# A change to a kernel

A Trainium2 kernel in raw Bass. Each change is traced through the code before it is run; then its result is given, and at the end why.

## The inputs

From the reference program:

~~~python
kernel_name = 'mk_audio_tower_d1_tok_audfeat768_r4_405c2b'
~~~

The reference program's inputs, by name, type and shape:

~~~text
x: float32 [4, 1024, 192]
L0_tok_w_dw: float32 [192, 1, 7]
L0_tok_b_dw: float32 [192]
L0_tok_w_pw: float32 [192, 192, 1]
L0_tok_b_pw: float32 [192]
L0_tok_gamma: float32 [192]
L0_tok_beta: float32 [192]
L0_attn_Wq: float32 [192, 192]
L0_attn_Wk: float32 [192, 192]
L0_attn_Wv: float32 [192, 192]
L0_attn_Wo: float32 [192, 192]
L0_ffn_Wg: float32 [192, 8]
L0_ffn_bg: float32 [8]
L0_ffn_W1: float32 [8, 192, 768]
L0_ffn_b1: float32 [8, 768]
L0_ffn_W2: float32 [8, 768, 192]
L0_ffn_b2: float32 [8, 192]
L0_ffn_Wv: float32 [192]
L0_ffn_bv: float32 []
L0_ffn_Wm: float32 [192]
L0_ffn_bm: float32 []
L0_ffn_Wo: float32 [2, 192]
L0_ffn_bo: float32 [192]
L0_ffn_bk_scale: float32 []
~~~

## The kernel

This version passes the check below. Parts that the changes do not touch are left out, as marked.

~~~python
from contextlib import ExitStack
import concourse.bass as bass
from concourse import mybir
P = 128
F32 = mybir.dt.float32
I32 = mybir.dt.int32
BF16 = mybir.dt.bfloat16
ALU = mybir.AluOpType
ACT = mybir.ActivationFunctionType
AX = mybir.AxisListType.X
B, S, D = 4, 1024, 192
DC = D // 2
TAPS = 7
HALO = TAPS // 2
N = S // 2
NT = N // P
TT = B * NT
NC = D // 2 + 1
NS = D // 2 - 1
HEADS, HD = 12, 16
QUAD = 32
HG = HEADS // 4
PARTS = 3
Q_PART = (0, 0, 0, 1, 1, 1, 2, 2)
K_PART = (0, 1, 2, 0, 1, 2, 0, 1)
PAIRS = HEADS // 2
E, HID = 8, 768
HC = HID // P
SLOT_TILES = TT + E - 1
KEEP = int(N * (1.0 - 0.6))
LCH = 32
CH = N // LCH
GR = 4
SL = LCH // GR
LEVELS = CH.bit_length() - 1
GROUP_SCALE = 2.0 ** -7
ROW = D + 2
EPS_LN = 1e-5
EPS_ATTN = 2e-12
V_MAX, CLAMP = 3.0, 10.0
MAGIC = float(0x5F3759DF)
RSQRT_ROUNDS = 3
class Steps:
    def __init__(self, eng, sem):
        self.eng, self.sem, self.count = eng, sem, 0
    def mark(self, ins):
        ins.then_inc(self.sem, 1)
        self.count += 1
        return ins
    def settle(self, but=0):
        self.eng.wait_ge(self.sem, self.count - but)
    def then(self, ins):
        self.mark(ins)
        self.settle()
def ahead(eng, sem, value):
    if not (isinstance(value, int) and value <= 0):
        eng.wait_ge(sem, value)
def build(nc, t):
    with ExitStack() as ctx:
        def sb(name, shape, dt=F32):
            return ctx.enter_context(nc.sbuf_tensor(name, shape, dt))
        def sem(name):
            return ctx.enter_context(nc.semaphore(name))
        ring = [ctx.enter_context(nc.psum_tensor(f"ring{i}", [P, 2, 512], F32)) for i in range(2)]
        att = [ctx.enter_context(nc.psum_tensor(f"att{i}", [P, 512], F32)) for i in range(HG)]
        misc = ctx.enter_context(nc.psum_tensor("misc", [P, 512], F32))
        ring4 = [r[:, :, :].rearrange("p a (b n) -> p (a b) n", b=2) for r in ring]
        wdw = sb("wdw", [DC, 2, TAPS])
        vec2 = sb("vec2", [DC, 2, 2])
# ... lines 70 to 76 left out
        wo = sb("wo", [P, HG, D])
        ident = sb("ident", [P, P])
        tri = sb("tri", [P, P])
        tri_strict = sb("tri_strict", [P, P])
        pick = sb("pick", [P, 4])
        steps = sb("steps", [P, NT - 1, NT])
        ones = sb("ones", [P, P])
        epscol = sb("epscol", [P, 1])
        rev = sb("rev", [P, E])
        thr = sb("thr", [P, TT])
        tidx = sb("tidx", [1, SLOT_TILES + 1])
        wgm = sb("wgm", [DC + 1, 2, E + 1])
        w1a = sb("w1a", [DC, E * HID])
        w2 = sb("w2", [P, E * HC * D])
        cos_n = w2[:, 0:NT * N].rearrange("p (i n) -> p i n", n=N)
        sin_n = w2[:, NT * N:2 * NT * N].rearrange("p (i n) -> p i n", n=N)
        at = 2 * NT * N
        xin = w2[0:DC, at:at + 2 * (S + 2 * HALO)].rearrange("p (c n) -> p c n", c=2)
        at += 2 * (S + 2 * HALO)
        assert at <= E * HC * D
        w1b_area = sb("w1b", [P, E * HID])
        w1b = w1b_area[0:DC + 1, :]
        stacks = w1b_area[:].bitcast(BF16).rearrange("p (s h n) -> p s h n", s=2, h=HEADS)
        q_stack, k_stack = stacks[:, 0, :, :], stacks[:, 1, :, :]
        idle = sb("idle", [P, 2 * P], BF16)
        wvrow = sb("wvrow", [P, D])
        bvcol = sb("bvcol", [P, 1])
        wof = sb("wof", [DC, D])
        scale3 = sb("scale3", [DC, 1])
        wide = sb("wide", [P, 2 * S])
        conv = wide[0:DC, :].rearrange("p (c n) -> p c n", c=2)
        pooled = sb("pooled", [DC, 2, N])
        gh = sb("gh", [P, NT, D])
        y = sb("y", [P, NT, D])
        taps = y[:].rearrange("p t d -> p (t d)")[0:DC, 0:TAPS * DC].rearrange("p (k c) -> p k c", k=TAPS)
        xn = sb("xn", [P, NT, D])
        xnT = sb("xnT", [DC + 1, 2, N])
        x2T = sb("x2T", [DC + 1, 2, N])
        q_area = sb("q_area", [DC + 1, 2 * HID])
        k_area = sb("k_area", [DC + 1, 2 * HID])
        assert PARTS * N <= 2 * HID
        q_parts, k_parts = ([area[0:DC, i * N:i * N + N].bitcast(BF16).rearrange("p (c n) -> p c n", c=2)
                             for i in range(PARTS)] for area in (q_area, k_area))
        rest = x2T[0:DC, :, :]
        va = sb("va", [P, NT, HEADS, QUAD])
        probs = sb("probs", [P, 4 * 2 * N])
        prob = probs[:].rearrange("p (a h n) -> p a h n", a=4, h=2)
        rden_wide = probs[:, 0:HG * NT * P].rearrange("p (g h c) -> p g h c", h=4, c=QUAD)
        pbias = sb("pbias", [P, HG * NT])
        oT = sb("oT", [P, HG, N])
        rden = sb("rden", [P, HG * NT, 4])
        h_all = sb("h_all", [P, TT, D])
        x2_all = sb("x2_all", [P, TT, ROW])
        stats = sb("stats", [P, NT, 6])
        mv = sb("mv", [P, NT, 2])
# ... lines 132 to 143 left out
        et = sb("et", [P, 6, E])
        pos = sb("pos", [P, TT])
        pos_i = sb("pos_i", [P, TT], I32)
        te = sb("te", [1, SLOT_TILES + 1])
        te_i = sb("te_i", [1, SLOT_TILES + 1], I32)
        mask = sb("mask", [P, TT])
        mask_t = sb("mask_t", [TT, P])
        score_t = sb("score_t", [TT, P])
        token_row = sb("token_row", [P, TT])
        xs = [probs[:, ROW * i:ROW * i + ROW] for i in range(2)]
        at = 2 * ROW
        ys = [probs[:, at + (D + 1) * i:at + (D + 1) * (1 + i)] for i in range(2)]
        at += 2 * (D + 1)
        hT = [probs[:, at + HID * i:at + HID * (i + 1)].rearrange("p (c n) -> p c n", n=P)
              for i in range(2)]
        w1_tile = [area[:].rearrange("p (k n) -> p k n", k=2) for area in (q_area, k_area)]
        meta = sb("meta", [P, SLOT_TILES, 2])
        target = [sb(f"target{i}", [P, 1], I32) for i in range(2)]
        b2 = oT[:].rearrange("p g n -> p (g n)")
        junk2 = gh[:].rearrange("p a b -> p (a b)")[:, 0:N]
        junk = y[:].rearrange("p a b -> p (a b)")[:, 0:N]
        xsT = [sb(f"xsT{i}", [DC + 1, 2, P]) for i in range(2)]
        v2 = sb("v2", [P, LCH])
        v_raw = sb("v_raw", [P, LCH])
        vv = sb("vv", [P, GR, SL, 2])
        neg_pos = sb("neg_pos", [P, 2])
        qq = sb("qq", [P, SL + 2, GR, 2, 2])
        qv = sb("qv", [P, GR, 2, 2])
        gm = sb("gm", [P, GR, 4, 4])
        gp = sb("gp", [P, GR, 4, 4])
        lm = [sb(f"lm{i}", [P, 4, 4]) for i in range(2)]
# ... lines 175 to 189 left out
        def dram(name, shape, dt=F32):
            return nc.dram_tensor(name, shape, dt, kind="Internal").ap()
        part_dram = [dram(f"{n}_parts", (PARTS, HD, HEADS, N), BF16) for n in "qk"]
        xs_dram = dram("tokens_by_expert", (SLOT_TILES * P, ROW))
        ffn_dram = dram("ffn_by_token", (B * N + SLOT_TILES * P, D + 1))
        v_lanes = ffn_dram[0:B * N, D:D + 1].rearrange("(c l) one -> c (l one)", l=LCH)
# ... lines 196 to 239 left out
        ones_rows = sem("bias_rows_ready")
# ... lines 241 to 250 left out
        s_sc_out, s_sc_in = sem("scores_stored"), sem("scores_spread")
        s_w1a, s_w1b, s_w2 = sem("w1a_loaded"), sem("w1b_loaded"), sem("w2_loaded")
        s_xs = [sem(f"slots_loaded{i}") for i in range(2)]
        xst_done, xst_copied = sem("slots_transposed"), sem("slots_t_copied")
        up_done, gelu_done = sem("up_done"), sem("gelu_done")
        s_meta, target_ready = sem("meta_loaded"), sem("targets_ready")
        dn_done, ys_copied = sem("down_done"), sem("expert_out_copied")
        w1_fetched = sem("w1_fetched")
        ys_ready, vc_ready = sem("expert_out_weighted"), sem("v_col_ready")
        s_ys = [sem(f"expert_out_stored{i}") for i in range(2)]
# ... lines 261 to 266 left out
        frac_ready, flip_done = sem("fraction_ready"), sem("backward_fraction_flipped")
        feat_ready, s_f3, f3_ones = sem("features_ready"), sem("features_spread"), sem("f3_ones")
        ft_done, out_ready = sem("feature_rows_done"), sem("output_ready")
        block = ctx.enter_context(nc.Block())
        CONV = [(wdw, "w_dw"), (vec2, "vec2"), (ident, "ident")]
        FRONT = [(wpw, "w_pw"), (dft_c, "dft_c"), (cos_n, "cos_n"), (sin_n, "sin_n")]
        ATTN = [(gamma, "gamma"), (beta, "beta"), (wq, "wq"), (wk, "wk"), (wv, "wv"),
                (tri, "tri"), (pick, "pick"), (steps, "steps"), (ones, "ones"), (epscol, "epscol")]
        MOE = [(tri_strict, "tri_strict"), (rev, "rev"), (thr, "thr"), (tidx, "tidx"), (wgm, "wgm"),
               (wvrow, "wvrow"), (bvcol, "bvcol"), (wof, "wof"), (scale3, "scale3"), (token_row, "token_row")]
        TILE_PAIRS = (SLOT_TILES - 1) // 2
        LAST_PAIR = TILE_PAIRS - 1
        assert SLOT_TILES % 2 == 1
        FIRST_SCATTERS = TT // 2 + TT // 4
        WARM_PROJECT, WARM_EXPERTS, WARM_FEATURES = 100, 32, 18
        POOL_BATCHES = B - 1
        def order(front, project, attend):
            front(0)
            project(0)
            front(1)
            attend(0)
            project(1)
            for b in range(1, B):
                if b + 1 < B:
                    front(b + 1)
                attend(b)
                if b + 1 < B:
                    project(b + 1)
        @block.sync
        def _(sp):
            def load(dst, name, s):
                sp.dma_start(dst if isinstance(dst, bass.AP) else dst[:], t[name]).then_inc(s, 16)
            def load_x(b):
                if b > 0:
                    sp.wait_ge(tap_sums_done, 1)
                    sp.wait_ge(conv_done, 2 * b)
                sp.dma_start(xin[:, :, HALO:HALO + S], t["x"][b]).then_inc(s_x, 16)
# ... lines 304 to 314 left out
            def front(b):
                if 0 < b < B - 1:
                    load_x(b + 1)
# ... lines 318 to 343 left out
            def attend(b):
                pass
            sp.dma_start(xs_dram, t["empty_rows"]).then_inc(s_fill, 16)
            for dst, name in MOE:
                load(dst, name, s_wm)
            sp.dma_start(w1a[:], t["w1a"]).then_inc(s_w1a, 16)
            order(front, project, attend)
            sp.wait_ge(row_done, B)
            sp.wait_ge(conv_done, 2 * B)
            sp.dma_start(w2[:], t["w2"]).then_inc(s_w2, 16)
            sp.wait_ge(s_done, 24 * B)
            for rows in (slice(0, DC), slice(DC, DC + 1)):
                sp.dma_start(w1b[rows, :], t["w1b"][rows, :]).then_inc(s_w1b, 16)
            sp.wait_ge(wo_done, B)
            sp.dma_start(b2, t["b2"].to_broadcast([P, E * D])).then_inc(s_w2, 16)
            sp.wait_ge(xt_done, B)
            load(scan_tab, "scan_tab", s_scan)
            sp.wait_ge(st_copied, 1)
            sp.dma_start(sc_dram.rearrange("(t n) -> t n", n=P), score_t[:]).then_inc(s_sc_out, 16)
            sp.wait_ge(s_sc_out, 16)
            sp.wait_ge(conv_done, 2 * B)
            sp.wait_ge(pw_done, 2 * B)
            sp.dma_start(wide[:], sc_dram[None, :].to_broadcast([P, B * N])).then_inc(s_sc_in, 16)
            sp.wait_ge(s_scatter[0], 16 * FIRST_SCATTERS)
            sp.wait_ge(s_scatter[1], 16 * (TT - FIRST_SCATTERS))
            def load_slots(i, slot):
                sp.dma_start(xs[slot], xs_dram[bass.ds(i * P, P), :]).then_inc(s_xs[slot], 16)
            def load_pair(i):
                for value, slot in ((2 * i, 1), (2 * i + 1, 0)):
                    ahead(sp, xst_done, value)
                    load_slots(value + 1, slot)
            load_slots(0, 0)
            sp.dma_start(meta[:], xs_dram[:, D:ROW].rearrange("(t p) k -> p t k", p=P)).then_inc(s_meta, 16)
            load_pair(0)
            with sp.Fori(1, TILE_PAIRS) as i:
                load_pair(i)
# ... lines 380 to 382 left out
            sp.wait_ge(s_ys[1], 16 * TILE_PAIRS)
            sp.dma_start(v_raw[0:B * CH, :], v_lanes, allow_slow_non_contiguous=True).then_inc(s_lane, 16)
            sp.wait_ge(t2_done, B)
            for b in range(B):
# ... lines 387 to 399 left out
        def _(pool):
# ... lines 401 to 407 left out
            def front(b):
                pass
            def project(b):
                pass
            def attend(b):
                if b == 0:
                    pool.wait_ge(s_wa, 16 * len(ATTN))
                for n in range(24 if b < POOL_BATCHES else 0):
                    pool.wait_ge(sq_done, 24 * b + n + 1)
                    diag = prob[:, n % 4, :, 0:P]
                    nc.gpsimd.tensor_tensor(diag, diag, tri[:, None, :].to_broadcast([P, 2, P]),
                                            ALU.mult).then_inc(p_ready, 1)
# ... lines 420 to 429 left out
            nc.gpsimd.memset(f3[0:3, :], 1.0).then_inc(f3_ones, 1)
            def store_slots(i, slot):
                pool.wait_ge(target_ready, i + 1)
                pool.wait_ge(vc_ready, i + 1)
                nc.gpsimd.indirect_dma_start(ffn_dram, bass.IndirectOffsetOnAxis(target[slot][:], 0),
                                             ys[slot], None).then_inc(s_ys[slot], 16)
            for i in range(SLOT_TILES):
                store_slots(i, i % 2)
# ... lines 438 to 443 left out
        def _(act):
            def front(b):
                for half in range(2):
                    act.wait_ge(col_done, 2 * b + half + 1)
                    if b > 0:
                        act.wait_ge(row_done, b)
                    nc.scalar.activation(gh[:, 2 * half:2 * half + 2, :], ring[0][:, half, :].rearrange(
                        "p (i n) -> p i n", i=2)[:, :, 0:D], ACT.Copy).then_inc(gh_copied, 1)
                act.wait_ge(row_done, b + 1)
                if b > 0:
                    act.wait_ge(xn_ready, b)
                nc.scalar.activation(y[:, :, 0:NC], ring4[1][:, :, 0:NC], ACT.Copy).then_inc(a_copied, 1)
            def attend(b):
                for n in range(24):
                    j = n // PAIRS
                    act.wait_ge(s_done, 24 * b + n + 1)
                    if n == 0 and b > 0:
                        act.wait_ge(den_spread, 3 * b)
                    if n >= 4 or b > 0:
                        act.wait_ge(av_done, 24 * b + n - 3)
                    w = N - P * j
                    nc.scalar.activation(prob[:, n % 4, :, 0:w], ring[n % 2][:, :, 0:w], ACT.Square,
                                         bias=ones[:, 0:1], scale=0.25).then_inc(sq_done, 1)
            def sums(b):
                for g in range(HG):
# ... lines 469 to 476 left out
                    for i in range(NT):
                        nc.scalar.activation(oT[:, g, P * i:P * i + P], att[g][:, P * i:P * i + P],
                                             ACT.Identity,
                                             bias=pbias[:, g * NT + i:g * NT + i + 1]).then_inc(ot_copied, 1)
            def project(b):
                act.wait_ge(xt_done, b + 1)
                if b > 0:
                    act.wait_ge(v_done, b)
                nc.scalar.activation(xnT[0:DC, :, :], ring[0][0:DC, :, :], ACT.Copy).then_inc(xt_copied, 1)
                if b > 0:
                    sums(b - 1)
                for s, part, ready1, ready2, rest_ready, r, out in (
# ... lines 489 to 491 left out
                    if b > 0:
                        act.wait_ge(out, 16 * 2 * PARTS * b)
                    nc.scalar.activation(part[0][:], ring[r][0:DC, :, :], ACT.Copy).then_inc(ready1, 1)
                    if r == 0:
                        act.wait_ge(v_done, b + 1)
# ... lines 497 to 508 left out
                nc.scalar.activation(pbias[:], misc[:, 0:HG * NT], ACT.Identity,
                                     bias=epscol[:, 0:1]).then_inc(pre_copied, 1)
            act.wait_ge(s_wc, 16 * len(CONV))
            act.wait_ge(tap_sums_done, 1)
            nc.scalar.activation(conv[:, 1, S // 2:], att[0][0:DC, :], ACT.Identity,
                                 bias=vec2[:, 0, 1:2]).then_inc(tap_sums_copied, 1)
            act.wait_ge(s_wa, 16 * len(ATTN))
            order(front, project, attend)
            sums(B - 1)
            act.wait_ge(t2_done, 1)
            for c in range(2):
                nc.scalar.activation(xnT[0:DC, c, :], att[c][0:DC, :], ACT.Copy).then_inc(t2_first_copied, 1)
            for b in range(1, B):
                act.wait_ge(t2_done, b + 1)
                if b >= 2:
                    act.wait_ge(lg_done, b - 1)
                nc.scalar.activation((xnT, x2T)[b % 2][0:DC, :, :], ring[b % 2][0:DC, :, :],
                                     ACT.Copy).then_inc(t2_copied, 1)
            act.wait_ge(nd_ready, 1)
            nc.scalar.activation(ex[:], ex[:], ACT.Exp).then_inc(ex_ready, 1)
            nc.scalar.activation(score[:], lg[:, :, E], ACT.Sigmoid).then_inc(sc_ready, 1)
            def copy_slots(i, slot):
                act.wait_ge(xst_done, i + 1)
                ahead(act, up_done, i - 1)
                nc.scalar.activation(xsT[slot][0:DC, :, :],
                                     att[slot][0:DC, 0:2 * P].rearrange("p (c n) -> p c n", c=2),
                                     ACT.Copy).then_inc(xst_copied, 1)
            def gelu(i, slot):
                act.wait_ge(up_done, i + 1)
                ahead(act, dn_done, i - 1)
                nc.scalar.activation(hT[slot].rearrange("p (a c) n -> p a (c n)", a=2),
                                     ring[slot][:, :, 0:HID // 2], ACT.Gelu_apprx_tanh).then_inc(gelu_done, 1)
            def pair(i, last=False):
                gelu(2 * i + 1, 1)
                copy_slots(2 * i + 2, 0)
                gelu(2 * i + 2, 0)
                if not last:
                    copy_slots(2 * i + 3, 1)
            copy_slots(0, 0)
            gelu(0, 0)
            copy_slots(1, 1)
            pair(0)
            with act.Fori(1, TILE_PAIRS - 1) as i:
                pair(i)
            pair(LAST_PAIR, last=True)
        @block.vector
        def _(dve):
            st = Steps(dve, dve_step)
            def convolve(b, halves=(0, 1)):
# ... lines 558 to 562 left out
                for half in halves:
                    at = S // 2 * half
                    chunks = 1 if b == 0 and half == 1 else 2
                    for tap in range(TAPS):
                        for c in range(chunks):
                            src = xin[:, c, at + tap:at + tap + S // 2]
                            dst = conv[:, c, at:at + S // 2]
                            w = wdw[:, c, tap:tap + 1]
                            if tap == 0:
# ... lines 572 to 610 left out
            def untangle(b):
                dve.wait_ge(a_copied, b + 1)
                sine = ring4[1][:, :, P:P + NS]
                st.then(nc.vector.tensor_tensor(y[:, :, D - 1:NC - 1:-1], y[:, :, 1:NC - 1], sine, ALU.add))
                st.then(nc.vector.tensor_tensor(y[:, :, 1:NC - 1], y[:, :, 1:NC - 1], sine, ALU.subtract))
                nc.vector.tensor_copy(nz[:, 0:1], y[:, 0, 0:1]).then_inc(y_done, 1)
# ... lines 617 to 629 left out
            def front(b):
                pool(b)
                if b == 0:
                    convolve(1, (0,))
                untangle(b)
                normalise(b)
                if b == 0:
                    convolve(1, (1,))
                elif b < B - 1:
                    convolve(b + 1)
# ... lines 640 to 652 left out
            def attend(b):
                if b < POOL_BATCHES:
                    return
                for n in range(24):
                    dve.wait_ge(sq_done, 24 * b + n + 1)
                    diag = prob[:, n % 4, :, 0:P]
                    nc.vector.scalar_tensor_tensor(diag, diag, 1.0, tri[:, None, :].to_broadcast([P, 2, P]),
                                                   ALU.add, ALU.mult).then_inc(p_ready_dve, 1)
            def normalise_again(b):
                layernorm(lambda i: h_all[:, NT * b + i, :], lambda i: x2_all[:, NT * b + i, 0:D])
                nc.vector.tensor_copy(nz[:, 0:1], x2_all[:, NT * b, 0:1]).then_inc(x2_ready, 1)
            def finish(b):
# ... lines 665 to 668 left out
                for g in range(HG):
                    dve.wait_ge(den_spread, 3 * b + g + 1)
                    nc.vector.tensor_tensor(oT[:, g, :], oT[:, g, :], ring[g // 2][:, g % 2, :], ALU.mult
                                            ).then_inc(o_ready, 1)
                if b == B - 1:
                    normalise_again(B - 2)
                dve.wait_ge(wo_done, b + 1)
                hb = h_all[:, NT * b:NT * b + NT, :]
                st.then(nc.vector.tensor_tensor(hb, hb, ring4[0][:, :, 0:D], ALU.add))
                nc.vector.tensor_copy(nz[:, 0:1], hb[:, 0, 0:1]).then_inc(attn_added, 1)
                if b != B - 2:
                    normalise_again(b)
            st.then(nc.vector.memset(nz[:], 0.0))
            for m in (xnT, x2T, xsT[0], xsT[1]):
                nc.vector.memset(m[DC:DC + 1, :, :], 1.0).then_inc(ones_rows, 1)
            dve.wait_ge(s_wc, 16 * len(CONV))
            nc.vector.tensor_tensor(taps, ident[0:DC, None, 0:DC].to_broadcast([DC, TAPS, DC]),
                                    wdw[:, 1, :, None].to_broadcast([DC, TAPS, DC]), ALU.mult
                                    ).then_inc(taps_ready, 1)
            dve.wait_ge(zeroed, 1)
            dve.wait_ge(pool_step, 1)
            convolve(0)
            order(front, project, attend)
            finish(B - 1)
            V = nc.vector
# ... lines 694 to 697 left out
            def over(ap):
                return ap[:, :, None].to_broadcast([P, TT, E])
# ... lines 700 to 706 left out
            dve.wait_ge(ex_ready, 1)
            st.mark(V.tensor_copy(x2_all[:, :, D + 1], token_row[:]))
            st.then(V.tensor_reduce(mx[:], ex[:], AX, ALU.add))
            st.then(V.reciprocal(x2_all[:, :, D], mx[:]))
            dve.wait_ge(cnt_done, 1)
            dve.wait_ge(oh_ready, 1)
            st.then(V.tensor_copy(cnt[:], att[1][:, 0:P].rearrange("p (t e) -> p e t", e=E)))
            flat = lambda ap: ap[:].rearrange("p e t -> p (e t)")
            st.then(V.tensor_tensor_scan(flat(incl), ones[:], flat(cnt), 0.0, ALU.mult, ALU.add))
# ... lines 716 to 724 left out
            st.then(V.tensor_tensor(excl[:], excl[:], base[:, :, None].to_broadcast([P, E, TT]), ALU.add))
            pre = att[0][:, 0:P].rearrange("p (t e) -> p t e", e=E)
            st.then(V.tensor_tensor(key[:], excl[:].rearrange("p e t -> p t e"), pre, ALU.add))
            st.then(V.tensor_tensor(key[:], key[:], oh[:], ALU.mult))
            st.then(V.tensor_reduce(pos[:], key[:], AX, ALU.add))
            V.tensor_copy(pos_i[:], pos[:]).then_inc(pos_ready, 1)
            tiles = wide[0:1, 0:(SLOT_TILES + 1) * E].rearrange("p (t e) -> p t e", e=E)
            st.then(V.tensor_tensor(tiles, tidx[:, :, None].to_broadcast([1, SLOT_TILES + 1, E]),
                                    ti[0:1, None, :].to_broadcast([1, SLOT_TILES + 1, E]), ALU.is_ge))
            st.then(V.tensor_reduce(te[:], tiles, AX, ALU.add))
            V.tensor_scalar(te_i[:], te[:], float(E - 1), None, ALU.min).then_inc(te_ready, 1)
            def fetch_w1(i, slot):
                e = dve.value_load(te_i[0:1, bass.ds(i, 1)], min_val=0, max_val=E - 1)
                ahead(dve, up_done, i - 1)
                for k, w in ((0, w1a), (1, w1b)):
                    V.tensor_copy(w1_tile[slot][0:DC + k, k, :], w[0:DC + k, bass.ds(e * HID, HID)]
                                  ).then_inc(w1_fetched, 1)
            dve.wait_ge(te_ready, 1)
            dve.wait_ge(s_w1a, 16)
            dve.wait_ge(s_w1b, 32)
            dve.wait_ge(s_w2, 32)
            dve.wait_ge(s_part_out[0], 16 * 2 * PARTS * B)
            dve.wait_ge(s_part_out[1], 16 * 2 * PARTS * B)
            dve.wait_ge(st_done, 1)
            V.tensor_copy(score_t[:], misc[0:TT, 256:256 + P]).then_inc(st_copied, 1)
            fetch_w1(0, 0)
            fetch_w1(1, 1)
            st.then(V.memset(qq[:, 0:2, :, :, :], 0.0))
            st.mark(V.memset(qq[:, 1, :, 0, 0:1], 1.0))
            st.mark(V.memset(qq[:, 0, :, 0, 1:2], 1.0))
            st.mark(V.memset(neg_pos[:, 0:1], -GROUP_SCALE))
            st.mark(V.memset(neg_pos[:, 1:2], GROUP_SCALE))
            st.then(V.tensor_scalar(wof[:], wof[:], scale3[:, 0:1], None, ALU.mult))
            dve.wait_ge(s_sc_in, 16)
            for i in range(TT):
# ... lines 760 to 767 left out
            V.tensor_copy(mask_t[:], misc[0:TT, 384:384 + P]).then_inc(mt_copied, 1)
            def copy_out(i, slot, pair):
                e = dve.value_load(te_i[0:1, bass.ds(i, 1)], min_val=0, max_val=E - 1)
                ahead(dve, s_ys[slot], 16 * pair)
                dve.wait_ge(dn_done, i + 1)
                out = ys[slot][:, 0:D]
                V.tensor_tensor(out, att[2][:, 0:D], b2[:, bass.ds(e * D, D)], ALU.add
                                ).then_inc(ys_copied, 1)
                dve.wait_ge(ys_copied, i + 1)
                V.tensor_scalar(out, out, meta[:, bass.ds(i, 1), 0], None, ALU.mult
                                ).then_inc(ys_ready, 1)
                V.tensor_copy(target[slot][:], meta[:, bass.ds(i, 1), 1]).then_inc(target_ready, 1)
                dve.wait_ge(ys_ready, i + 1)
                V.tensor_tensor_reduce(junk[:, 0:D], out, wvrow[:], 1.0, 0.0, ALU.mult, ALU.add,
                                       ys[slot][:, D:D + 1]).then_inc(vc_ready, 1)
            def copy_pair(i):
                fetch_w1(2 * i + 2, 0)
                copy_out(2 * i, 0, i)
                fetch_w1(2 * i + 3, 1)
                copy_out(2 * i + 1, 1, i)
# ... lines 788 to 814 left out
            def times(dst, later, earlier):
                st.then(V.tensor_tensor(gp[:], later[:, :, None, :].to_broadcast([P, 4, 4, 4]),
                                        earlier.rearrange("p k j -> p j k")[:, None, :, :]
                                        .to_broadcast([P, 4, 4, 4]), ALU.mult))
                return V.tensor_reduce(dst, gp[:], AX, ALU.add)
# ... lines 820 to 888 left out
        def _(pe):
            def keep_clock(n, bank=att[2]):
                for _ in range(n):
                    nc.tensor.matmul(bank[:, 0:2 * P], idle[:, 0:P], idle[:], start=True, stop=True)
# ... lines 893 to 969 left out
                def scores(n):
                    j, pr = divmod(n, PAIRS)
                    if n >= 2:
                        pe.wait_ge(sq_done, 24 * b + n - 1)
                    for h in (2 * pr, 2 * pr + 1):
                        last = nc.tensor.matmul(ring[n % 2][:, h % 2, 0:N - P * j],
                                                k_stack[:, h, P * j:P * j + P], q_stack[:, h, P * j:N],
                                                start=True, stop=True)
                    last.then_inc(s_done, 1)
# ... lines 979 to 1004 left out
            def turn(b):
                pe.wait_ge(x2_ready, b + 1)
                if b == 1:
                    pe.wait_ge(attn_added, B)
                if b >= 3:
                    pe.wait_ge(t2_copied, b - 2)
                for c in range(2):
                    dst = att[c][0:DC, :] if b == 0 else ring[b % 2][0:DC, c, :]
                    for i in range(NT):
                        last = nc.tensor.transpose(dst[:, P * i:P * i + P],
                                                   x2_all[:, NT * b + i, DC * c:DC * c + DC], ident[:])
                last.then_inc(t2_done, 1)
            def logits(b):
                for i in range(NT):
                    at = 16 * (NT * b + i)
                    for c in range(2):
                        last = nc.tensor.matmul(misc[:, at:at + E + 1],
                                                (xnT, x2T)[b % 2][0:DC + c, c, P * i:P * i + P],
                                                wgm[0:DC + c, c, :], start=(c == 0), stop=(c == 1))
                last.then_inc(lg_done, 1)
            def finish(b):
                for g in range(HG):
                    if g == 0:
                        pe.wait_ge(pre_copied, min(b + 2, B))
                    else:
                        keep_clock(5, att[g - 1])
                    pe.wait_ge(ot_copied, 12 * b + NT * (g + 1))
                    for i in range(NT):
                        at = 64 + 4 * (NT * g + i)
                        last = nc.tensor.matmul(misc[:, at:at + 4], oT[:, g, P * i:P * i + P], pick[:],
                                                start=True, stop=True)
                last.then_inc(den_done, 1)
                if b < B - 1:
# ... lines 1038 to 1046 left out
                for g in range(HG):
                    for i in range(NT):
                        last = nc.tensor.transpose(ring[g // 2][:, g % 2, P * i:P * i + P],
                                                   rden_wide[:, NT * g + i, :, :].rearrange("p h c -> p (h c)"),
                                                   ident[:])
                    last.then_inc(den_spread, 1)
                if b < B - 1:
                    keep_clock(8)
                else:
                    pe.wait_ge(s_wm, 16 * len(MOE))
                    pe.wait_ge(ones_rows, 4)
                    pe.wait_ge(t2_first_copied, 2)
                    logits(0)
                pe.wait_ge(o_ready, 3 * b + 3)
                for i in range(NT):
                    for g in range(HG):
                        last = nc.tensor.matmul(ring4[0][:, i, 0:D], oT[:, g, P * i:P * i + P], wo[:, g, :],
                                                start=(g == 0), stop=(g == HG - 1))
                last.then_inc(wo_done, 1)
            pe.wait_ge(idle_zeroed, 1)
# ... lines 1067 to 1069 left out
            for tap in range(TAPS):
                last = nc.tensor.matmul(att[0][0:DC, :], taps[:, tap, :],
                                        xin[:, 1, S // 2 + tap:S + tap], start=(tap == 0), stop=(tap == TAPS - 1))
            last.then_inc(tap_sums_done, 1)
# ... lines 1074 to 1101 left out
                pe.wait_ge(t2_copied, b)
                logits(b)
            pe.wait_ge(oh_ready, 1)
            ohf = oh[:].rearrange("p t e -> p (t e)")
            nc.tensor.matmul(att[0][:, 0:P], tri_strict[:], ohf, start=True, stop=True)
            nc.tensor.matmul(att[1][:, 0:P], ones[:], ohf, start=True, stop=True).then_inc(cnt_done, 1)
            pe.wait_ge(sc_ready, 1)
            nc.tensor.transpose(misc[0:TT, 256:256 + P], score[:], ident[:]).then_inc(st_done, 1)
            def turn_slots(i, slot, loads):
                pe.wait_ge(s_xs[slot], 16 * loads)
                ahead(pe, xst_copied, i - 1)
                for c in range(2):
                    last = nc.tensor.transpose(att[slot][0:DC, P * c:P * c + P], xs[slot][:, DC * c:DC * c + DC],
                                               ident[:])
                last.then_inc(xst_done, 1)
            def up(i, slot):
                pe.wait_ge(w1_fetched, 2 * i + 2)
                pe.wait_ge(xst_copied, i + 1)
                ahead(pe, gelu_done, i - 1)
                for c in range(HC):
                    for k in range(2):
                        last = nc.tensor.matmul(ring[slot][:, c // 3, P * (c % 3):P * (c % 3) + P],
                                                w1_tile[slot][0:DC + k, k, P * c:P * c + P],
                                                xsT[slot][0:DC + k, k, :], start=(k == 0), stop=(k == 1))
                last.then_inc(up_done, 1)
            def down(i, slot):
                e = pe.value_load(te_i[0:1, bass.ds(i, 1)], min_val=0, max_val=E - 1)
                pe.wait_ge(gelu_done, i + 1)
                ahead(pe, ys_copied, i)
                for c in range(HC):
                    last = nc.tensor.matmul(att[2][:, 0:D], hT[slot][:, c, :],
                                            w2[:, bass.ds((e * HC + c) * D, D)],
                                            start=(c == 0), stop=(c == HC - 1))
                last.then_inc(dn_done, 1)
            pe.wait_ge(te_ready, 1)
            pe.wait_ge(st_copied, 1)
            pe.wait_ge(s_w2, 32)
            def expert_pair(i, last=False):
                up(2 * i + 1, 1)
                turn_slots(2 * i + 2, 0, i + 2)
                down(2 * i, 0)
                up(2 * i + 2, 0)
                if not last:
                    turn_slots(2 * i + 3, 1, i + 2)
                down(2 * i + 1, 1)
# ... lines 1147 to 1151 left out
            pe.wait_ge(mask_ready, 1)
            nc.tensor.transpose(misc[0:TT, 384:384 + P], mask[:], ident[:]).then_inc(mt_done, 1)
            expert_pair(0)
            with pe.Fori(1, TILE_PAIRS - 1) as i:
                expert_pair(i)
            expert_pair(LAST_PAIR, last=True)
            down(SLOT_TILES - 1, 0)
            pe.wait_ge(ys_copied, SLOT_TILES)
            pe.wait_ge(s_scan, 16)
            pe.wait_ge(s_lane, 16)
            nc.tensor.matmul(misc[:, 256:256 + LCH], both_ways, v_raw[0:B * CH, :], start=True, stop=True
                             ).then_inc(lanes_turned, 1)
            for i in range(LEVELS):
                pe.wait_ge(lm_ready, i + 1)
                at = misc[:, 16 * i:16 * i + 16]
                nc.tensor.matmul(at, shift[i], lm[i % 2][:].rearrange("p i j -> p (i j)"), start=True, stop=False)
                nc.tensor.matmul(at, ident[:], unit[i], start=False, stop=True).then_inc(lm_shifted, 1)
            pe.wait_ge(lm_ready, LEVELS + 1)
            nc.tensor.matmul(misc[:, 64:68], shift[0], lm[LEVELS % 2][:, :, 0], start=True, stop=False)
# ... lines 1171 to 1174 left out
            nc.tensor.matmul(misc[0:B * CH, P:P + 2 * LCH], flip, fa[:].rearrange("p k l g -> p (k l g)"),
                             start=True, stop=True).then_inc(flip_done, 1)
            keep_clock(WARM_FEATURES)
            pe.wait_ge(feat_ready, 1)
# ... lines 1179 to 1188 left out
def layouts(inp, np):
    a = {k: np.asarray(v) for k, v in inp.items()}
    def chunked(w):
        return np.ascontiguousarray(w.reshape(2, DC, -1).transpose(1, 0, 2))
# ... lines 1193 to 1205 left out
    ang = 2 * np.pi * ((n[:, None] * n[None, :]) % N) / N
    o["cos_n"] = np.ascontiguousarray(np.cos(ang).astype(f).reshape(NT, P, N).transpose(1, 0, 2))
    o["sin_n"] = np.ascontiguousarray(np.sin(ang).astype(f).reshape(NT, P, N).transpose(1, 0, 2))
    d = np.arange(D)
    ang = 2 * np.pi * ((d[:, None] * d[None, :]) % D) / D
    o["dft_c"] = chunked(np.concatenate([np.cos(ang[:, :NC]), np.sin(ang[:, 1:NC - 1])], 1).astype(f))
    p = np.arange(P)
    o["ident"] = np.eye(P, dtype=f)
    o["tri"] = (p[:, None] <= p[None, :]).astype(f)
    o["tri_strict"] = (p[:, None] < p[None, :]).astype(f)
# ... lines 1216 to 1221 left out
    o["tidx"] = np.arange(SLOT_TILES + 1).astype(f)[None, :]
    o["empty_rows"] = np.zeros((SLOT_TILES * P, ROW), f)
    o["empty_rows"][:, D + 1] = B * N + np.arange(SLOT_TILES * P)
    o["token_row"] = (P * np.arange(TT)[None, :] + p[:, None]).astype(f)
    shifts = [((p[:, None] + 2 ** i == p[None, :]) & (p[None, :] % CH >= 2 ** i)).astype(f) for i in range(LEVELS)]
    units = [np.where(p[:, None] % CH < 2 ** i, np.eye(4).reshape(1, 16), 0).astype(f) for i in range(LEVELS)]
    m = np.arange(B * CH)
    turned = 2 * B * CH - 1 - m
    both_ways = (p[:, None] == p[None, :]) | (p[:, None] == (2 * B * CH - 1 - p)[None, :])
    o["scan_tab"] = np.concatenate(shifts + units + [(p[:, None] == turned[None, :]).astype(f),
                                                       both_ways.astype(f)], 1)
    wgm = np.zeros((DC + 1, 2, E + 1), f)
    wgm[:DC, :, :E] = chunked(a["L0_ffn_Wg"])
    wgm[:DC, :, E] = a["L0_ffn_Wm"].reshape(2, DC).T
    wgm[DC, 1, :E] = a["L0_ffn_bg"]
    wgm[DC, 1, E] = a["L0_ffn_bm"]
    o["wgm"] = wgm
    w1 = a["L0_ffn_W1"].reshape(E, 2, DC, HID).transpose(1, 2, 0, 3).reshape(2, DC, E * HID)
    o["w1a"] = np.ascontiguousarray(w1[0])
    o["w1b"] = np.concatenate([w1[1], a["L0_ffn_b1"].reshape(1, E * HID)], 0)
    o["w2"] = np.ascontiguousarray(a["L0_ffn_W2"].reshape(E, HC, P, D).transpose(2, 0, 1, 3).reshape(P, -1))
    o["b2"] = np.ascontiguousarray(a["L0_ffn_b2"].reshape(1, -1))
    o["wvrow"] = np.ascontiguousarray(np.broadcast_to(a["L0_ffn_Wv"], (P, D)))
    o["bvcol"] = np.ascontiguousarray(np.broadcast_to(a["L0_ffn_bv"], (P, 1)))
    o["wof"] = np.concatenate([a["L0_ffn_Wo"], a["L0_ffn_bo"][None, :], np.zeros((DC - 3, D), f)], 0)
    o["scale3"] = np.ascontiguousarray(np.broadcast_to(a["L0_ffn_bk_scale"], (DC, 1)))
    return o
def kernel(**inputs):
    import numpy as np
    import concourse.bacc as bacc
    from concourse.bass_utils import run_bass_kernel_spmd as run
    nc = bacc.Bacc("TRN2", target_bir_lowering=False, num_devices=1)
    arrays, t = {}, {}
    for name, a in layouts(inputs, np).items():
        arrays[f"in_{name}"] = a
        t[name] = nc.dram_tensor(f"in_{name}", a.shape, mybir.dt.from_np(a.dtype), kind="ExternalInput").ap()
    t["out"] = nc.dram_tensor("out_0", (B * N, D), F32, kind="ExternalOutput").ap()
    build(nc, t)
    r = run(nc, [arrays], core_ids=[0])
    return r.results[0]["out_0"].reshape(B, N, D)
~~~

## The check

Each version is built for the chip and then run in the instruction-level simulator with its race detector on. The run must end, and the outputs must be finite and agree with the reference within bounds. A version can fail by a data race, a semaphore race, a deadlock, NaN or inf, wrong values, a read of memory that it has not written, or a refusal by the build. The simulator fills memory that was never written with NaN and refuses most reads of bytes that still belong to an earlier tile.

## Change 1, to the kernel above

~~~diff
--- before.py
+++ after.py
@@ -26,6 +26,7 @@
 PAIRS = HEADS // 2
 E, HID = 8, 768
 HC = HID // P
+UPS = HC // 2
 SLOT_TILES = TT + E - 1
 KEEP = int(N * (1.0 - 0.6))
 LCH = 32
@@ -86,7 +87,8 @@
         thr = sb("thr", [P, TT])
         tidx = sb("tidx", [1, SLOT_TILES + 1])
         wgm = sb("wgm", [DC + 1, 2, E + 1])
-        w1a = sb("w1a", [DC, E * HID])
+        w1a = sb("w1a", [P, E * HID])
+        b1t = sb("b1t", [P, E * HC])
         w2 = sb("w2", [P, E * HC * D])
         cos_n = w2[:, 0:NT * N].rearrange("p (i n) -> p i n", n=N)
         sin_n = w2[:, NT * N:2 * NT * N].rearrange("p (i n) -> p i n", n=N)
@@ -95,7 +97,7 @@
         at += 2 * (S + 2 * HALO)
         assert at <= E * HC * D
         w1b_area = sb("w1b", [P, E * HID])
-        w1b = w1b_area[0:DC + 1, :]
+        w1b = w1b_area[:, 0:E * HID // 2]
         stacks = w1b_area[:].bitcast(BF16).rearrange("p (s h n) -> p s h n", s=2, h=HEADS)
         q_stack, k_stack = stacks[:, 0, :, :], stacks[:, 1, :, :]
         idle = sb("idle", [P, 2 * P], BF16)
@@ -112,8 +114,8 @@
         xn = sb("xn", [P, NT, D])
         xnT = sb("xnT", [DC + 1, 2, N])
         x2T = sb("x2T", [DC + 1, 2, N])
-        q_area = sb("q_area", [DC + 1, 2 * HID])
-        k_area = sb("k_area", [DC + 1, 2 * HID])
+        q_area = sb("q_area", [P, 2 * HID])
+        k_area = sb("k_area", [P, 2 * HID])
         assert PARTS * N <= 2 * HID
         q_parts, k_parts = ([area[0:DC, i * N:i * N + N].bitcast(BF16).rearrange("p (c n) -> p c n", c=2)
                              for i in range(PARTS)] for area in (q_area, k_area))
@@ -150,19 +152,21 @@
         mask_t = sb("mask_t", [TT, P])
         score_t = sb("score_t", [TT, P])
         token_row = sb("token_row", [P, TT])
-        xs = [probs[:, ROW * i:ROW * i + ROW] for i in range(2)]
-        at = 2 * ROW
+        xs = [probs[:, 2 * P * i:2 * P * i + 2 * P] for i in range(2)]
+        at = 2 * 2 * P
         ys = [probs[:, at + (D + 1) * i:at + (D + 1) * (1 + i)] for i in range(2)]
         at += 2 * (D + 1)
         hT = [probs[:, at + HID * i:at + HID * (i + 1)].rearrange("p (c n) -> p c n", n=P)
               for i in range(2)]
-        w1_tile = [area[:].rearrange("p (k n) -> p k n", k=2) for area in (q_area, k_area)]
+        w1_wide = [area[:, 0:HID] for area in (q_area, k_area)]
+        w1_pair = [area[:, HID:HID + HID // 2] for area in (q_area, k_area)]
+        b1_col = [area[:, HID + HID // 2:HID + HID // 2 + HC] for area in (q_area, k_area)]
         meta = sb("meta", [P, SLOT_TILES, 2])
         target = [sb(f"target{i}", [P, 1], I32) for i in range(2)]
         b2 = oT[:].rearrange("p g n -> p (g n)")
         junk2 = gh[:].rearrange("p a b -> p (a b)")[:, 0:N]
         junk = y[:].rearrange("p a b -> p (a b)")[:, 0:N]
-        xsT = [sb(f"xsT{i}", [DC + 1, 2, P]) for i in range(2)]
+        xsT = [sb(f"xsT{i}", [P, 2, P]) for i in range(2)]
         v2 = sb("v2", [P, LCH])
         v_raw = sb("v_raw", [P, LCH])
         vv = sb("vv", [P, GR, SL, 2])
@@ -273,7 +277,8 @@
         ATTN = [(gamma, "gamma"), (beta, "beta"), (wq, "wq"), (wk, "wk"), (wv, "wv"),
                 (tri, "tri"), (pick, "pick"), (steps, "steps"), (ones, "ones"), (epscol, "epscol")]
         MOE = [(tri_strict, "tri_strict"), (rev, "rev"), (thr, "thr"), (tidx, "tidx"), (wgm, "wgm"),
-               (wvrow, "wvrow"), (bvcol, "bvcol"), (wof, "wof"), (scale3, "scale3"), (token_row, "token_row")]
+               (wvrow, "wvrow"), (bvcol, "bvcol"), (wof, "wof"), (scale3, "scale3"), (token_row, "token_row"),
+               (b1t, "b1t")]
         TILE_PAIRS = (SLOT_TILES - 1) // 2
         LAST_PAIR = TILE_PAIRS - 1
         assert SLOT_TILES % 2 == 1
@@ -352,8 +357,7 @@
             sp.wait_ge(conv_done, 2 * B)
             sp.dma_start(w2[:], t["w2"]).then_inc(s_w2, 16)
             sp.wait_ge(s_done, 24 * B)
-            for rows in (slice(0, DC), slice(DC, DC + 1)):
-                sp.dma_start(w1b[rows, :], t["w1b"][rows, :]).then_inc(s_w1b, 16)
+            sp.dma_start(w1b, t["w1b"]).then_inc(s_w1b, 16)
             sp.wait_ge(wo_done, B)
             sp.dma_start(b2, t["b2"].to_broadcast([P, E * D])).then_inc(s_w2, 16)
             sp.wait_ge(xt_done, B)
@@ -367,7 +371,8 @@
             sp.wait_ge(s_scatter[0], 16 * FIRST_SCATTERS)
             sp.wait_ge(s_scatter[1], 16 * (TT - FIRST_SCATTERS))
             def load_slots(i, slot):
-                sp.dma_start(xs[slot], xs_dram[bass.ds(i * P, P), :]).then_inc(s_xs[slot], 16)
+                sp.dma_start(xs[slot][:, 0:D], xs_dram[bass.ds(i * P, P), 0:D]).then_inc(s_xs[slot], 16)
+                sp.dma_start(xs[slot][:, D:2 * P], xs_dram[bass.ds(i * P, P), P:D]).then_inc(s_xs[slot], 16)
             def load_pair(i):
                 for value, slot in ((2 * i, 1), (2 * i + 1, 0)):
                     ahead(sp, xst_done, value)
@@ -530,14 +535,16 @@
             def copy_slots(i, slot):
                 act.wait_ge(xst_done, i + 1)
                 ahead(act, up_done, i - 1)
-                nc.scalar.activation(xsT[slot][0:DC, :, :],
-                                     att[slot][0:DC, 0:2 * P].rearrange("p (c n) -> p c n", c=2),
+                nc.scalar.activation(xsT[slot][:], att[slot][:, 0:2 * P].rearrange("p (c n) -> p c n", c=2),
                                      ACT.Copy).then_inc(xst_copied, 1)
             def gelu(i, slot):
+                act.wait_ge(w1_fetched, 3 * i + 3)
                 act.wait_ge(up_done, i + 1)
                 ahead(act, dn_done, i - 1)
-                nc.scalar.activation(hT[slot].rearrange("p (a c) n -> p a (c n)", a=2),
-                                     ring[slot][:, :, 0:HID // 2], ACT.Gelu_apprx_tanh).then_inc(gelu_done, 1)
+                for c in range(HC):
+                    nc.scalar.activation(hT[slot][:, c, :], ring[slot][:, c % 2, P * (c // 2):P * (c // 2) + P],
+                                         ACT.Gelu_apprx_tanh, bias=b1_col[slot][:, c:c + 1]
+                                         ).then_inc(gelu_done, 1)
             def pair(i, last=False):
                 gelu(2 * i + 1, 1)
                 copy_slots(2 * i + 2, 0)
@@ -679,7 +686,7 @@
                 if b != B - 2:
                     normalise_again(b)
             st.then(nc.vector.memset(nz[:], 0.0))
-            for m in (xnT, x2T, xsT[0], xsT[1]):
+            for m in (xnT, x2T):
                 nc.vector.memset(m[DC:DC + 1, :, :], 1.0).then_inc(ones_rows, 1)
             dve.wait_ge(s_wc, 16 * len(CONV))
             nc.vector.tensor_tensor(taps, ident[0:DC, None, 0:DC].to_broadcast([DC, TAPS, DC]),
@@ -736,12 +743,13 @@
             def fetch_w1(i, slot):
                 e = dve.value_load(te_i[0:1, bass.ds(i, 1)], min_val=0, max_val=E - 1)
                 ahead(dve, up_done, i - 1)
-                for k, w in ((0, w1a), (1, w1b)):
-                    V.tensor_copy(w1_tile[slot][0:DC + k, k, :], w[0:DC + k, bass.ds(e * HID, HID)]
-                                  ).then_inc(w1_fetched, 1)
+                V.tensor_copy(w1_wide[slot], w1a[:, bass.ds(e * HID, HID)]).then_inc(w1_fetched, 1)
+                V.tensor_copy(w1_pair[slot], w1b[:, bass.ds(e * (HID // 2), HID // 2)]).then_inc(w1_fetched, 1)
+                ahead(dve, gelu_done, HC * (i - 1))
+                V.tensor_copy(b1_col[slot], b1t[:, bass.ds(e * HC, HC)]).then_inc(w1_fetched, 1)
             dve.wait_ge(te_ready, 1)
             dve.wait_ge(s_w1a, 16)
-            dve.wait_ge(s_w1b, 32)
+            dve.wait_ge(s_w1b, 16)
             dve.wait_ge(s_w2, 32)
             dve.wait_ge(s_part_out[0], 16 * 2 * PARTS * B)
             dve.wait_ge(s_part_out[1], 16 * 2 * PARTS * B)
@@ -1054,7 +1062,7 @@
                     keep_clock(8)
                 else:
                     pe.wait_ge(s_wm, 16 * len(MOE))
-                    pe.wait_ge(ones_rows, 4)
+                    pe.wait_ge(ones_rows, 2)
                     pe.wait_ge(t2_first_copied, 2)
                     logits(0)
                 pe.wait_ge(o_ready, 3 * b + 3)
@@ -1108,27 +1116,31 @@
             pe.wait_ge(sc_ready, 1)
             nc.tensor.transpose(misc[0:TT, 256:256 + P], score[:], ident[:]).then_inc(st_done, 1)
             def turn_slots(i, slot, loads):
-                pe.wait_ge(s_xs[slot], 16 * loads)
+                pe.wait_ge(s_xs[slot], 32 * loads)
                 ahead(pe, xst_copied, i - 1)
-                for c in range(2):
-                    last = nc.tensor.transpose(att[slot][0:DC, P * c:P * c + P], xs[slot][:, DC * c:DC * c + DC],
-                                               ident[:])
-                last.then_inc(xst_done, 1)
+                nc.tensor.transpose(att[slot][:, 0:P], xs[slot][:, 0:P], ident[:])
+                nc.tensor.transpose(att[slot][:, P:2 * P], xs[slot][:, P:2 * P], ident[:]).then_inc(xst_done, 1)
             def up(i, slot):
-                pe.wait_ge(w1_fetched, 2 * i + 2)
+                pe.wait_ge(w1_fetched, 3 * i + 2)
                 pe.wait_ge(xst_copied, i + 1)
-                ahead(pe, gelu_done, i - 1)
-                for c in range(HC):
-                    for k in range(2):
-                        last = nc.tensor.matmul(ring[slot][:, c // 3, P * (c % 3):P * (c % 3) + P],
-                                                w1_tile[slot][0:DC + k, k, P * c:P * c + P],
-                                                xsT[slot][0:DC + k, k, :], start=(k == 0), stop=(k == 1))
+                ahead(pe, gelu_done, HC * (i - 1))
+                for m in range(UPS):
+                    out = [ring[slot][:, q, P * m:P * m + P] for q in range(2)]
+                    for q in range(2):
+                        c = 2 * m + q
+                        nc.tensor.matmul(out[q], w1_wide[slot][:, P * c:P * c + P], xsT[slot][:, 0, :],
+                                         start=True, stop=False)
+                    for q in range(2):
+                        rows = slice((D - P) * q, (D - P) * (q + 1))
+                        last = nc.tensor.matmul(out[q], w1_pair[slot][rows, P * m:P * m + P],
+                                                xsT[slot][rows, 1, :], start=False, stop=True)
                 last.then_inc(up_done, 1)
             def down(i, slot):
                 e = pe.value_load(te_i[0:1, bass.ds(i, 1)], min_val=0, max_val=E - 1)
-                pe.wait_ge(gelu_done, i + 1)
                 ahead(pe, ys_copied, i)
                 for c in range(HC):
+                    if c % 2 == 0:
+                        pe.wait_ge(gelu_done, HC * i + c + 2)
                     last = nc.tensor.matmul(att[2][:, 0:D], hT[slot][:, c, :],
                                             w2[:, bass.ds((e * HC + c) * D, D)],
                                             start=(c == 0), stop=(c == HC - 1))
@@ -1236,9 +1248,10 @@
     wgm[DC, 1, :E] = a["L0_ffn_bg"]
     wgm[DC, 1, E] = a["L0_ffn_bm"]
     o["wgm"] = wgm
-    w1 = a["L0_ffn_W1"].reshape(E, 2, DC, HID).transpose(1, 2, 0, 3).reshape(2, DC, E * HID)
-    o["w1a"] = np.ascontiguousarray(w1[0])
-    o["w1b"] = np.concatenate([w1[1], a["L0_ffn_b1"].reshape(1, E * HID)], 0)
+    w1 = a["L0_ffn_W1"].transpose(1, 0, 2)
+    o["w1a"] = np.ascontiguousarray(w1[:P].reshape(P, E * HID))
+    o["w1b"] = np.ascontiguousarray(w1[P:].reshape(D - P, E, UPS, 2, P).transpose(3, 0, 1, 2, 4).reshape(P, -1))
+    o["b1t"] = np.ascontiguousarray(a["L0_ffn_b1"].reshape(E, HC, P).transpose(2, 0, 1).reshape(P, -1))
     o["w2"] = np.ascontiguousarray(a["L0_ffn_W2"].reshape(E, HC, P, D).transpose(2, 0, 1, 3).reshape(P, -1))
     o["b2"] = np.ascontiguousarray(a["L0_ffn_b2"].reshape(1, -1))
     o["wvrow"] = np.ascontiguousarray(np.broadcast_to(a["L0_ffn_Wv"], (P, D)))
~~~

### Trace

1. Hunks in order.
- `UPS = 3`.
- `w1a` grows to [128, 6144]; new `b1t` [128, 48].
- `w1b` becomes `w1b_area[:, 0:3072]`, all partitions.
- `q_area`, `k_area` grow to 128 partitions.
- `xs` slots are 256 wide, so `ys` and `hT` move inside `probs`. `w1_wide`, `w1_pair`, `b1_col` replace `w1_tile`.
- `xsT` becomes [128, 2, 128].
- `b1t` joins `MOE` (`s_wm`).
- One `w1b` DMA, `s_w1b` reaches 16.
- `load_slots` issues two DMAs on `s_xs[slot]`.
- `copy_slots` covers 128 partitions. `gelu` waits on `w1_fetched` and issues six activations with bias.
- `ones_rows` has two memsets.
- `fetch_w1` has three copies and a `gelu_done` wait; the `s_w1b` wait is 16.
- PE: `ones_rows` 2, `turn_slots`, `up`, `down`.
- Host layouts.

2. Space. Fewer partitions already reserve the bytes on all 128, so `w1a`, the two areas and `xsT` cost nothing more. `b1t` adds 192 bytes. In `probs` (4096 columns): `xs` 0..512, `ys` 512..898, `hT` 898..2434, inside. In each area (1536 columns): wide 0..768, pair 768..1152, bias 1152..1158, disjoint.

3. Maths. `xs` columns 0:192 hold features 0..191 and columns 192:256 hold `xs_dram[..., P:D]`, features 128..191 again. The second transpose of columns 128:256 puts features 128..191 on partitions 0..63 and again on 64..127. The host `w1b` has shape (64, E, 3, 2, 128) transposed to (q, d, e, m, p): partition 64q+d, column e·384+m·128+p, hidden unit (2m+q)·128+p. `w1_pair[slot][rows, P*m:...]` with `rows` 64q..64q+64 is therefore chunk c = 2m+q, matching `w1_wide[:, P*c:...]`. `gelu` reads `ring[slot][:, c % 2, P*(c//2)]`, which is q = c%2, m = c//2. `b1t` has partition p, column e·6+c, and the matmul output has hidden units on partitions, so the per-partition bias fits `func(scale*in + bias)`. The sums agree with the old ones.

4. Written-bits. Can `start=True` on `out[1]` wipe the open group of `out[0]`? The Trainium skill, PSUM — Partial Sum Buffer, states that the first flag clears only the 2 KiB bank holding the output. `ring[slot]` is [128, 2, 512] fp32, so q selects the bank. Per bank the order is: start at m=0, accumulate m=0, start at m=1, accumulate m=1, and so on; one open group at a time.

5. Row tiles. The K=64 matmuls use rows 0..63 (q=0) and 64..127 (q=1), with both operands starting on the same partition, 0 or 64. The same page warns that different row tiles must not write one bank at once. These two write different banks. Their neighbours in the same bank are full 128-row matmuls, which overlap every row group and are not a second tile of that tiling mode; the Trainium skill, TensorE, states that matmuls start and end in program order. This is the sharpest new access, closed by `out = [ring[slot][:, q, ...] for q in range(2)]`.

6. `w1_fetched`. DVE calls `fetch_w1` for tiles 0, 1, then 2i+2, 2i+3, three increments each on a FIFO engine. `up(0)` waits 2, `up(1)` 5, `up(22)` 68: wide and pair of that tile. `gelu(0)` waits 3, `gelu(22)` 69 = 3·23. Only DVE increments it.

7. Overwrite of the fetch targets. `ahead(dve, up_done, i - 1)` still guards wide and pair against `up(i-2)`. For `b1_col`, `HC*(i-1)`: i=2 gives 6, all six activations of tile 0; i=22 gives 126, tiles 0..20, the last user of slot 0. For i=0,1 the value is ≤ 0 and skipped. The areas were `q_parts`/`k_parts` on partitions 0..95; the waits on `s_part_out` precede the first fetch. Partitions 96..127 are written by the copies before any read.

8. Is `b1t` loaded before DVE reads it? PE waits `s_wm >= 16*len(MOE)` = 176 in `finish(B-1)`, ahead of the matmuls that raise `wo_done`; DVE waits `wo_done` in its own `finish(B-1)` and later on `cnt_done` and `st_done`. The chain orders it. `w1b` keeps `sp.wait_ge(s_done, 24 * B)` against the stacks, and one DMA meets the 16.

9. `s_xs`. Both DMAs of a slot share the semaphore, and PE waits the full 32 per load: `turn_slots(2,0,2)` waits 64, tile 22 waits 32·12 = 384. Can a later load fill the count early? The load of tile v+1 waits `xst_done >= v`, so tile 4 is issued only after the transposes of tile 2, which follow PE's wait. No partial count is waited on. `xst_done` sits on the second transpose, the last matmul. The destinations 0:192 and 192:256 are disjoint; `xs_dram` is wholly written by `empty_rows`. The calls for tiles 0 and 1 lie in lines 1147 to 1151, which are left out; the scaling is inside the function.

10. Moved `probs` regions. The old span 0..2310 already overlaid `prob` and `rden_wide`; the new span ends at 2434, still attention bytes. `load_slots` follows the scatter waits and `st_copied`, `gelu` follows `attend` and waits on `up_done`, all downstream of `av` and `den_spread` through `wo_done`.

11. `gelu_done`, six per tile. `up(i)` waits 6(i−1): all of `gelu(i-2)`, the last reader of that ring, so no bank is shared with ACT. `down(i)` waits 6i+2, 6i+4, 6i+6 before c = 0, 2, 4, covering chunks c and c+1; `down(22)` ends at 138 = 6·23. ACT writes later `hT` chunks while PE reads earlier ones, disjoint columns. `ahead(act, dn_done, i - 1)` still guards `hT`. The matmul into `att[2]` follows `ys_copied`.

12. Deadlock? PE order: up1, turn2, down0, up2, turn3, down1. DVE: fetch2, copy_out0, fetch3, copy_out1. fetch2 needs `up_done` 1 and gelu0, which needs fetch0 only. down0 needs gelu0. copy_out0 needs down0. up2 needs fetch2's first two copies and `xst_copied` 3; ACT runs gelu1 (fetch1, up1) then copy_slots2. fetch3 needs gelu1, available. The DVE work between fetch1 and fetch2 waits on nothing new. Each wait points to an older tile or to an earlier stage of the same tile.

13. `xsT` and `ones_rows`. `copy_slots` writes all of `xsT[slot]` from `att[slot][:, 0:256]`, which both transposes fill on 128 partitions. The removed memsets carried only two increments; the printed waiter now asks 2. The expression `HC * (i - 1)` in hardware loops has the form of `2 * i + 2`.

14. Weighing. Counts, layouts and bank use all close in the printed lines. The riskiest new access is the pair of 64-row matmuls, kept in separate banks by `ring[slot][:, q, ...]`; next are the 192 added bytes of SBUF, whose total cannot be formed. The version is expected to pass.

Verdict before the run: it passes the check (chance of passing: 77 in 100).

### Result

The version passed the check. It also gave the right result on a Trainium2 chip.

## Why change 1 passed

A near version failed with a data race:

~~~text
PsumBankConflict: PSUM bank conflict (core 0): Activation READ(ring0) and the earlier PE WRITE(ring0) both use PSUM bank 0, partitions 0-31, and nothing orders them: the earlier instruction is PE instruction #1373 and engine Activation is only synchronized with PE instructions through #1368.
Prior Instruction I-4482 :  PE Matmult out=[dt.float32@ring0_set+256:[[1024, 128], [1, 128]]] in=[dt.float32@xsT0_set:[[256, 128], [1, 128]], dt.float32@q_area_set+512:[[1536, 128], [1, 128]]] start_tensor_calc=True stop_tensor_calc=False tile_size=(128, 128) tile_position=(0, 0) 
[cut]
~~~

From that version to this one:

~~~diff
--- before.py
+++ after.py
@@ -535,13 +535,12 @@
             def copy_slots(i, slot):
                 act.wait_ge(xst_done, i + 1)
-                ahead(act, up_done, UPS * (i - 1))
+                ahead(act, up_done, i - 1)
                 nc.scalar.activation(xsT[slot][:], att[slot][:, 0:2 * P].rearrange("p (c n) -> p c n", c=2),
                                      ACT.Copy).then_inc(xst_copied, 1)
             def gelu(i, slot):
                 act.wait_ge(w1_fetched, 3 * i + 3)
+                act.wait_ge(up_done, i + 1)
                 ahead(act, dn_done, i - 1)
                 for c in range(HC):
-                    if c % 2 == 0:
-                        act.wait_ge(up_done, UPS * i + c // 2 + 1)
                     nc.scalar.activation(hT[slot][:, c, :], ring[slot][:, c % 2, P * (c // 2):P * (c // 2) + P],
                                          ACT.Gelu_apprx_tanh, bias=b1_col[slot][:, c:c + 1]
@@ -744,5 +743,5 @@
             def fetch_w1(i, slot):
                 e = dve.value_load(te_i[0:1, bass.ds(i, 1)], min_val=0, max_val=E - 1)
-                ahead(dve, up_done, UPS * (i - 1))
+                ahead(dve, up_done, i - 1)
                 V.tensor_copy(w1_wide[slot], w1a[:, bass.ds(e * HID, HID)]).then_inc(w1_fetched, 1)
                 V.tensor_copy(w1_pair[slot], w1b[:, bass.ds(e * (HID // 2), HID // 2)]).then_inc(w1_fetched, 1)
@@ -1136,5 +1135,5 @@
                         last = nc.tensor.matmul(out[q], w1_pair[slot][rows, P * m:P * m + P],
                                                 xsT[slot][rows, 1, :], start=False, stop=True)
-                    last.then_inc(up_done, 1)
+                last.then_inc(up_done, 1)
             def down(i, slot):
                 e = pe.value_load(te_i[0:1, bass.ds(i, 1)], min_val=0, max_val=E - 1)
~~~

The tightest place is `ring[slot]`, which `up` writes and `gelu` reads. `ring[slot]` is [128, 2, 512] fp32, so q picks the bank, and all three column blocks m = 0, 1, 2 of a given q share that bank. The Trainium skill, PSUM — Partial Sum Buffer, states that two engines on one bank and quadrant collide even at disjoint columns. Two lines keep them apart: `last.then_inc(up_done, 1)` stands after the m loop, on the twelfth matmul, and `gelu` begins with `act.wait_ge(up_done, i + 1)`. In the other direction `ahead(pe, gelu_done, HC * (i - 1))` holds `up(i)` until all six activations of tile i−2 are done.

The near version incremented `up_done` once per m and waited `UPS * i + c // 2 + 1`, so ACT read block m while PE could still write block m+1. In the message, I-4482 writes `ring0_set+256` from `q_area_set+512` with start set: m = 2, q = 0, c = 4, bank 0. ACT was synchronized only through #1368; counting four matmuls per m, #1373 opens m = 2 and #1368 closes m = 0, so the reader is likely the c = 0 activation. By that skill page such a collision would raise an error and corrupt reads on a chip (not run).

The trace in hindsight. The forecast was right. One clause is false as written: step 12 says gelu0 needs fetch0 only, but `gelu(0, 0)` also waits for `up_done` to reach 1; the conclusion of no deadlock stands. Steps 4 to 7 and 11 decided it. Step 11 closed PE writing `ring` after ACT, but no step quoted `act.wait_ge(up_done, i + 1)` against the single increment after the m loop, the line the near version broke; step 14 ranked the 64-row matmuls as riskiest instead. Steps 9, 10 and 12 leaned on left-out lines (the first `turn_slots` calls, the increments of `av_done`, the DVE work before `copy_pair`), and step 13 guessed that `HC * (i - 1)` builds in hardware loops. The result settles those, the SBUF total, and, by the chip run, the row-tile doubt.

To carry over. When the matmul outputs of a tile are regrouped into column blocks of shared PSUM banks, check that the reading engine waits for the last matmul into that bank, not only for its own columns, or that the later matmuls into that bank wait for the read.
